# A change to a kernel

A Trainium2 kernel in raw Bass. Each change is traced through the code before it is run; then its result is given, and at the end why.

## The inputs

From the reference program:

~~~python
kernel_name = 'mk_gnn_preln_d2_gnn_r8_0da2e2'
~~~

The reference program's inputs, by name, type and shape:

~~~text
x: float32 [12500, 32]
src: int32 [200000]
dst: int32 [200000]
edge_attr_3: float32 [200000, 3]
L0_gnn_stn1_w: float32 [125, 1, 64]
L0_gnn_stn1_b: float32 [64]
L0_gnn_stn2_w: float32 [125, 64, 64]
L0_gnn_stn2_b: float32 [64]
L0_gnn_stn3_w: float32 [64, 64]
L0_gnn_stn3_b: float32 [64]
L0_gnn_stn4_w: float32 [64, 3]
L0_gnn_stn4_b: float32 [3]
L0_gnn_conv_w: float32 [125, 32, 32]
L0_gnn_conv_b: float32 [32]
L1_gnn_W_gat: float32 [32, 128]
L1_gnn_attn_l: float32 [4, 32]
L1_gnn_attn_r: float32 [4, 32]
L1_gnn_W_ih: float32 [96, 128]
L1_gnn_W_hh: float32 [96, 32]
L1_gnn_b_ih: float32 [96]
L1_gnn_b_hh: float32 [96]
~~~

## The kernel

This version passes the check below. Parts that the changes do not touch are left out, as marked.

~~~python
from contextlib import ExitStack
import concourse.bass as bass
from concourse import mybir
F32 = mybir.dt.float32
BF16 = mybir.dt.bfloat16
I32 = mybir.dt.int32
U32 = mybir.dt.uint32
ALU = mybir.AluOpType
ACT = mybir.ActivationFunctionType
X = mybir.AxisListType.X
P = 128
N = 12500
E = 200000
NB = -(-N // P)
NP = NB * P
NT = 1568
EP = P * NT
LAST = E - (P - 1) * NT
G = 8
NG = NT // G
WN = 4
NW = P // WN
NQ = NW // G
SPREADS = 4
ROW = 8
EPS = 1e-5
FEAT = 32
HID = 64
K = 125
HEADS = 4
BIG = 1e30
BT = 18
BANKS = 4
KEEP = 20
BROWS = BT * P
# ... lines 36 to 41 left out
GW = FEAT + HEADS
RUN = 40
BLANK = 14
AT_RING = 4
AT_SLOT = 8
AT_TURNS = NT // (AT_RING * AT_SLOT)
AT_TURN_BITS = (AT_RING * AT_SLOT * P).bit_length() - 1
RING = 4
SET = 7
GW2 = NW // 2
SLOT_OF = (4, 4)
RWORDS = HID + KEEP
def bc(ap, shape):
    return ap.to_broadcast(shape)
class Chain:
    def __init__(self, eng, sem):
        self.eng, self.sem, self.n = eng, sem, 0
# ... lines 59 to 67 left out
    def sem(name):
        return ctx.enter_context(nc.semaphore(name))
    return sb, ps, sem
def constants(nc, c, d, sem):
    ready, chain_sem = sem("const_iota"), sem("const_chain")
    with nc.Block() as block:
# ... lines 74 to 78 left out
        def _(dve):
# ... lines 80 to 89 left out
            half, quarter = P // 2, P // 4
# ... lines 91 to 121 left out
def load_nodes_and_edges(nc, c, d, sem):
    cleared, keys_loaded, attr_loaded, loaded, chain_sem, var_ready, std_ready = (
# ... lines 124 to 126 left out
        sb, _, _ = allocators(nc, ctx)
# ... lines 128 to 183 left out
def count_and_prefix(nc, c, d, sem):
# ... lines 185 to 188 left out
    stored, act_c = sem("cnt_stored"), sem("cnt_sorted")
    with nc.Block() as block, ExitStack() as ctx:
        sb, ps, _ = allocators(nc, ctx)
# ... lines 192 to 211 left out
        need = sb("cnt_need", [1, NB])
# ... lines 213 to 215 left out
        def _(dve):
# ... lines 217 to 225 left out
            def prefix(k, cnt):
# ... lines 227 to 260 left out
            first = turned[0:NB, 0:P].rearrange("p (w n) -> p w n", n=WN)[:, :, 0]
# ... lines 262 to 327 left out
        def _(pe):
# ... lines 329 to 335 left out
            def sums(k, cnt):
# ... lines 337 to 356 left out
        def _(sp):
            sp.wait_ge(off_made, 1)
            sp.dma_start(d.off[0].rearrange("(b w) -> b w", w=NW), off[:, :]).then_inc(stored, 16)
            sp.wait_ge(stored, 16)
            sp.dma_start(starts[0:1, :], d.off[0].rearrange("(a w) -> a w", a=1)).then_inc(stored, 16)
            sp.wait_ge(stored, 32)
            sp.sem_inc(act_c, 1)
def sort_edges(nc, c, d, sem):
# ... lines 365 to 372 left out
    sums = sem("rk_sums")
# ... lines 374 to 376 left out
    pool_turn = sem("rk_pool_turn")
# ... lines 378 to 380 left out
    with nc.Block() as block, ExitStack() as ctx:
        sb, ps, _ = allocators(nc, ctx)
# ... lines 383 to 386 left out
        earlier = sb("rk_earlier", [P, 2, P])
        in_tile, before = sb("rk_in_tile", [P, 2, G]), sb("rk_before", [P, 2, G])
# ... lines 389 to 394 left out
        rows = ps("rk_rows_ps", [P, 2, G, P])
# ... lines 396 to 398 left out
        def _(dve):
# ... lines 400 to 407 left out
            dve.memset(earlier[:, 0, :], 1.0).then_inc(earlier_made, 1)
            dve.tensor_copy(earlier[:, 1, :], c.before[:, :]).then_inc(earlier_made, 1)
            dve.wait_ge(earlier_made, 2)
            dve.sem_inc(sums, 4)
            dve.sem_inc(place_made, 2)
            hots(0, 0)
            with dve.Fori(0, NG // 2) as i:
                for u in range(2):
# ... lines 416 to 420 left out
                    for j in range(G):
                        odd = j % 2
                        dve.scalar_tensor_tensor(
                            junk[:, u, j // 2, odd:2 * odd + 1, :], rows[:, u, j - odd:j + 1, :],
                            c.src[:, bass.ds(g * G + j, 1)], earlier[:, 1 - odd:2, :], ALU.is_equal, ALU.mult,
                            accum_out=in_tile[:, u, j:j + 1]).then_inc(sums, 1)
                        dve.wait_ge(looked, g * G + j + 1)
                        dve.tensor_tensor_reduce(junk_l[:, u, j, :], look[:, j % 2, 0:NB], hi_hot[:, u, j, :], 1.0, 0.0,
                                                 ALU.mult, ALU.add, before[:, u, j:j + 1]).then_inc(sums, 1)
                    dve.wait_ge(sums, (g + 1) * 2 * G + 4)
# ... lines 431 to 434 left out
        def _(sp):
            rows_v = d.rows4[0:EP, :].rearrange("(k p t) w -> k p (t w)", p=P, t=BLANK)
# ... lines 437 to 441 left out
            sp.dma_start(d.rows4[EP:EP + P, :], blank[:, 0, :]).then_inc(blank_stored, 16)
# ... lines 443 to 447 left out
        def _(pe):
# ... lines 449 to 467 left out
            with pe.Fori(0, NG // 2) as i:
                for u in range(2):
                    g = i * 2 + u
                    for k in range(G // 2):
# ... lines 472 to 477 left out
                        for j in (2 * k, 2 * k + 1):
                            pe.wait_ge(sums, g * 2 * G + 2 * j + 2)
# ... lines 480 to 485 left out
        def _(act):
            def take_cols(g, u):
                act.activation(cols[:, u, :], c.src[:, bass.ds(g * G, G)], ACT.Copy).then_inc(cols_made, 1)
# ... lines 489 to 497 left out
            with act.Fori(0, NG // 2) as i:
                for u in range(2):
# ... lines 500 to 503 left out
                    act.activation(rec[:, u, :, :], c.rec[:, bass.ds(g * G, G), :], ACT.Copy).then_inc(rec_ready, 1)
# ... lines 505 to 513 left out
        def _(pool):
# ... lines 515 to 519 left out
            with pool.Fori(0, NG // 2) as i:
                for u in range(2):
# ... lines 522 to 524 left out
                    pool.sem_inc(pool_turn, 1)
# ... lines 526 to 531 left out
def block_loop(eng, passes, body, before=None, end=None):
# ... lines 533 to 541 left out
class Offsets:
    def __init__(self, sb, sem, name, first, n, count):
        self.first, self.count = first, count
        self.now = sb(f"{name}_off_now", [1, n], I32)
        self.ready = sem(f"{name}_off_ready")
        self.taken = sem(f"{name}_off_taken")
    def load(self, sp):
        sp.dma_start(self.now[0:1, :], self.first).then_inc(self.ready, 16)
    def next_pass(self, sp, o):
        sp.wait_ge(self.ready, o + 16)
        sp.sem_inc(self.taken, 1)
    def step(self, dve, o):
# ... lines 554 to 558 left out
def hat_sides(act, c, pos, hat, sides, bend, bent, count, ready):
    for j, knot, scale in ((0, 0, -4.0), (4, 1, 4.0)):
        act.activation(hat[:, :, :, j], pos, ACT.Relu, bias=c.knots[:, knot:knot + 1], scale=scale)
    for k, knot, scale in ((0, 2, -4.0), (1, 3, 4.0)):
        act.activation(sides[:, :, :, k], pos, ACT.Relu, bias=c.knots[:, knot:knot + 1], scale=scale)
    act.activation(bend, pos, ACT.Abs, bias=c.knots[:, 3:4], scale=4.0).then_inc(bent, 1)
    act.wait_ge(bent, count)
    act.activation(hat[:, :, :, 2], bend, ACT.Relu, bias=c.knots[:, 0:1], scale=-1.0).then_inc(ready, 1)
def conv_of_ones(nc, c, d, sem, conv_out):
    loaded = [sem(f"c1_loaded{u}") for u in range(2)]
# ... lines 569 to 578 left out
    kept = sem("c1_kept")
    indexed = sem("c1_indexed")
    sides_made, bent, hats_made = sem("c1_sides"), sem("c1_bent"), sem("c1_hats")
    act_turn = sem("c1_act_turn")
    steps = 3
    half = BT // 2
    with nc.Block() as block, ExitStack() as ctx:
        sb, ps, _ = allocators(nc, ctx)
        rin = sb("c1_rin", [P, 2, BT, ROW])
# ... lines 588 to 594 left out
        sums = sb("c1_sums", [K, 2, P])
        wsb = sb("c1_w", [K, HID])
        offsets = Offsets(sb, sem, "c1", c.block_start[0:1, 0, :], NB, BROWS)
# ... lines 598 to 600 left out
        def _(sp):
            offsets.load(sp)
            sp.dma_start(wsb[:, :], d.stn1_w.rearrange("k i o -> k (i o)")).then_inc(weight_loaded, 16)
            def next_pass(o):
                offsets.next_pass(sp, o)
            def body(b, pair, u):
# ... lines 607 to 609 left out
                sp.dma_start(rin[:, u, :, :], d.rec[bass.ds(off, BROWS), :].rearrange("(p t) w -> p t w", t=BT))\
                    .then_inc(loaded[u], 16)
            block_loop(sp, c.block_passes[:, 0:1], body, before=next_pass)
        @block.vector
        def _(dve):
            dve.memset(conv_out, 0.0).then_inc(cleared, 1)
            dve.memset(keep[:, :, :, :], 0.0).then_inc(cleared, 1)
            dve.memset(c.dst_at[:, NT:NT + RING * max(SLOT_OF)], 0).then_inc(cleared, 1)
            dve.wait_ge(cleared, 3)
            dve.sem_inc(added, 2)
            def body(b, pair, u):
# ... lines 621 to 623 left out
                def make_mark(t):
                    w = slice(t, t + half)
                    dve.tensor_tensor(mark[:, u, w, :], bc(rel[:, w].unsqueeze(2), [P, half, P]),
                                      bc(c.ramp[:, :].unsqueeze(1), [P, half, P]), ALU.is_equal).then_inc(mark_made, 1)
# ... lines 628 to 635 left out
                dve.wait_ge(loaded[u], pair * 16 + 16)
# ... lines 637 to 653 left out
            def next_pass(o):
                dve.wait_ge(kept, o * (NB * 16) + (NB * 16 + 32))
                offsets.step(dve, o)
            block_loop(dve, c.block_passes[:, 0:1], body, end=next_pass)
        @block.tensor
        def _(pe):
            pe.wait_ge(weight_loaded, 16)
            pe.matmul(back[0][0:1, 0:1], c.zeros[:, 0:1], c.zeros[:, 0:1], start=True, stop=True).then_inc(summed, 2)
            def mix(b, item, u):
# ... lines 663 to 666 left out
                pe.matmul(back[u][:, 0:HID], sums[:, u, :], wsb[:, :], start=False, stop=True).then_inc(mixed, 1)
            def body(b, pair, u):
                item = pair * 2 + u
                pe.wait_ge(sums_taken, item + 1)
                for t in range(BT):
                    if t % half == 0:
                        pe.wait_ge(mark_made, item * 2 + t // half + 1)
                        pe.wait_ge(basis_made, item * 2 + t // half + 1)
# ... lines 675 to 682 left out
        def _(act):
            with nc.allow_non_contiguous_dma(reason="one word of each record"):
                act.dma_start(c.dst_at[:, 0:NT].unsqueeze(2), d.rec[0:EP, 1:2].rearrange("(t p) w -> p t w", p=P).bitcast(U32)).then_inc(indexed, 16)
# ... lines 686 to 688 left out
            act.sem_inc(kept, 32)
# ... lines 690 to 693 left out
            def prepare(b, pair, u):
                item = pair * 2 + u
                act.wait_ge(loaded[u], pair * 16 + 16)
                act.wait_ge(kept, item * 16 + 16)
                act.activation(keep[:, u, :, 0:1], rin[:, u, :, 0:1], ACT.Copy).then_inc(copied, 1)
                act.activation(keep[:, u, :, 1:4], rin[:, u, :, 2:5], ACT.Copy).then_inc(copied, 1)
                hat_sides(act, c, rin[:, u, :, 2:5], hat[:, u, :, :, :], sides[:, u, :, :, :], bend[:, u, :, :], bent,
                          item + 1, sides_made)
            def store(b, pair, u):
# ... lines 703 to 705 left out
                act.wait_ge(kept, item * 16 + 32)
                act.sem_inc(act_turn, 1)
                off = act.value_load(offsets.now[0:1, bass.ds(b, 1)], min_val=0, max_val=EP)
                act.dma_start(d.rows[bass.ds(off, BROWS), HID:HID + KEEP].rearrange("(p t) w -> p t w", t=BT),
                              keep[:, u, :, :]).then_inc(kept, 16)
            def take_sums(item, u):
                act.wait_ge(summed, item + 3)
                act.activation(sums[:, u, :], acc[u][:, 0:P], ACT.Copy).then_inc(sums_taken, 1)
            n = act.value_load(c.block_passes[:, 0:1], min_val=1, max_val=EP // BROWS + 1)
            with act.Fori(0, n) as o:
                offsets.next_pass(act, o)
                for u in range(2):
                    prepare(u, o * (NB // 2), u)
                with act.Fori(0, NB // 2 - 1) as h:
                    pair = o * (NB // 2) + h
                    for u in range(2):
                        store(h * 2 + u, pair, u)
                        take_sums(pair * 2 + u, u)
# ... lines 724 to 727 left out
                for u in range(2):
                    store(NB - 2 + u, pair, u)
                    take_sums(pair * 2 + u, u)
                for u in range(2):
                    take(NB - 2 + u, pair * 2 + u, u)
            act.wait_ge(indexed, 16)
def flow_conv(nc, c, d, sem, name, turn, table, width, feats, outs, weight, conv_out, moved):
    first_word = HID - width
    words = width + (KEEP if moved is None else 4)
    src_word = width
    gathered = c.gathered[turn]
    stored = c.stored[turn]
# ... lines 740 to 746 stand in the diff
    spread_made = sem(f"{name}_spread_made")
    summed = sem(f"{name}_summed")
    taken = sem(f"{name}_taken")
    mixed = sem(f"{name}_mixed")
    mixed_taken = sem(f"{name}_mixed_taken")
    turned = sem(f"{name}_turned")
    added = sem(f"{name}_added")
    weight_loaded = sem(f"{name}_weight")
    need_ready = sem(f"{name}_need_ready")
    cleared = sem(f"{name}_cleared")
    pieces = GW2 // 2
    slot = SLOT_OF[turn]
    tiles = RING * slot
    turns, slots = NT // tiles, NT // slot
    loads = 16 * (GW2 if moved is None else GW2 + 1)
    steps = 4 if moved is None else 9
    placed, bent, sides_made = sem(f"{name}_placed"), sem(f"{name}_bent"), sem(f"{name}_sides_made")
    pair = 2 * WN * feats
    half = NB // 2
    bufs = 2 if moved is None else 4
    if moved is None:
        b_loaded, b_neg, b_scaled, b_bent, b_lifted, b_hidden, b_turned, b_copied = (
            sem(f"mt_{x}") for x in ("loaded", "neg", "scaled", "bent", "lifted", "hidden", "turned", "copied"))
        b_pe_turn, b_act_turn = sem("mt_pe_turn"), sem("mt_act_turn")
        b_mixed, b_low, b_opened, b_deep, b_moved, b_rowed, b_stored, b_clear = (
            sem(f"mt_{x}") for x in ("mixed", "low", "opened", "deep", "moved", "rowed", "stored", "clear"))
    with nc.Block() as block, ExitStack() as ctx:
        sb, ps, _ = allocators(nc, ctx)
        ring = sb(f"{name}_ring", [P, RING, slot, width])
        at = sb(f"{name}_at", [P, 2, RING, slot], U32)
        rin = sb(f"{name}_rin", [P, bufs, GW2, words])
        rel = sb(f"{name}_rel", [P, GW2])
        mark = sb(f"{name}_mark", [P, 2, GW2, WN])
        plane = sb(f"{name}_plane", [P, 2, GW2, 5, 5])
        basis = sb(f"{name}_basis_sb", [P, bufs, GW2, 25, 5])
        spread = sb(f"{name}_spread_sb", [P, bufs, GW2, feats, WN])
        sums = sb(f"{name}_sums", [K, feats, 2 * P])
        wsb = sb(f"{name}_w", [K, feats, outs])
        mix_sb = sb(f"{name}_mix_sb", [P, 2 * P])
        need = sb(f"{name}_need", [1, NB], I32)
        strips = P // outs
        stack = {2: c.stack2[:, :], 4: c.stack4[:, :]}[strips]
        offsets = Offsets(sb, sem, name, d.off[0].rearrange("(a w) -> a w", a=1), NB * NW, P)
# ... lines 790 to 792 left out
        if moved is None:
            bias2 = sb("mt_bias2", [P, HID])
            w3, b3, b3_neg = sb("mt_w3", [HID, HID]), sb("mt_b3", [HID, 1]), sb("mt_b3_neg", [HID, 1])
            w4, b4 = sb("mt_w4", [HID, 3]), sb("mt_b4", [1, 3])
            v1, under1, over1, fall1, hid2 = (sb(f"mt_{n}", [P, 2, HID]) for n in ("v1", "under1", "over1", "fall1", "hid2"))
            hid2_t, under2, over2, fall2, hid3 = (sb(f"mt_{n}", [HID, 2 * P]) for n in ("hid2_t", "under2", "over2",
                                                                                     "fall2", "hid3"))
            step = sb("mt_step", [P, 2, 4])
            turn_ps, deep_ps = ps("mt_turn_ps", [P, 512]), ps("mt_deep_ps", [P, 512])
        if moved is not None:
            trow = sb(f"{name}_trow", [P, bufs, GW2 * WN, 4])
            tsel = sb(f"{name}_tsel", [P, GW2, WN, 3])
            pos, tsrc = sb(f"{name}_pos", [P, 2, GW2, 3]), sb(f"{name}_tsrc", [P, GW2, 3])
            sides, bend = sb(f"{name}_sides", [P, 2, GW2, 3, 2]), sb(f"{name}_bend", [P, GW2, 3])
            hat = sb(f"{name}_hat", [P, 2, GW2, 3, 5])
        head = 2 if moved is None else 0
        def earlier(f, i, item, n):
            if moved is None and not (isinstance(i, int) and i < n):
# ... lines 811 to 817 stand in the diff
            def gather_slot(h, u):
                for j in range(slot):
# ... lines 820 to 843 stand in the diff
                turn_of_slots(i * 2 + 1, 1)
                turn_of_slots(i * 2 + 2, 0)
# ... lines 846 to 854 stand in the diff
            if moved is None:
                sp.dma_start(bias2[:, :], broadcast_row(d.stn2_b, HID)).then_inc(b_loaded, 16)
                sp.dma_start(w3[:, :], d.stn3_w).then_inc(b_loaded, 16)
                sp.dma_start(b3[:, :], d.stn3_b.rearrange("(o a) -> o a", a=1)).then_inc(b_loaded, 16)
# ... lines 859 to 895 stand in the diff
            dve.tensor_copy(need[:, :], c.need[:, turn, :]).then_inc(need_ready, 1)
            dve.wait_ge(cleared, 1)
            dve.sem_inc(added, 1)
            dve.sem_inc(spread_made, bufs * pieces)
            if moved is None:
                dve.memset(step[:, :, :], 0.0).then_inc(b_clear, 1)
                dve.wait_ge(b_loaded, 16 * 5)
                dve.tensor_scalar(b3_neg[:, :], b3[:, :], -1.0, None, ALU.mult).then_inc(b_neg, 1)
            def scale(i, item):
                dve.wait_ge(added, item + 2)
                two = bass.ds(i * 2, 2)
                dve.tensor_tensor(v1[:, :, :], conv_out[:, two, :], bc(c.rdeg[:, two].unsqueeze(2), [P, 2, HID]), ALU.mult)\
                    .then_inc(b_scaled, 1)
                dve.wait_ge(b_scaled, item * 2 + 1)
                dve.tensor_tensor(v1[:, :, :], v1[:, :, :], bc(bias2[:, :].unsqueeze(1), [P, 2, HID]), ALU.add)\
                    .then_inc(b_scaled, 1)
            def hide(i, item):
# ... lines 913 to 916 left out
            def deepen(i, item):
# ... lines 918 to 921 left out
            def body(b, item, pair_item, v, q):
                m = item * 2 + q
                r = (v * 2 + q) % bufs
                used = pair_item if bufs == 4 else item
                def after_step(n):
                    dve.wait_ge(seq, m * steps + n)
                def make_spread(*ks):
                    for k in ks:
                        w = slice(k * 2, k * 2 + 2)
                        dve.tensor_tensor(spread[:, r, w, :, :], bc(mark[:, q, w, :].unsqueeze(2), [P, 2, feats, WN]),
                                          bc(rin[:, r, w, 0:feats].unsqueeze(3), [P, 2, feats, WN]), ALU.mult)\
                            .then_inc(spread_made, 1)
                        dve.wait_ge(spread_made, (m + bufs) * pieces + k + 1)
# ... lines 935 to 938 left out
                def make_plane(h):
                    dve.tensor_tensor(plane[:, q, :, :, :], bc(h[:, :, 0, :].unsqueeze(3), [P, GW2, 5, 5]),
                                      bc(h[:, :, 1, :].unsqueeze(2), [P, GW2, 5, 5]), ALU.mult).then_inc(seq, 1)
# ... lines 942 to 950 left out
                dve.wait_ge(loaded[r], (used + 1) * loads)
                dve.wait_ge(summed, m * pieces + pieces)
# ... lines 953 to 965 left out
                dve.tensor_tensor(pos[:, q, :, :], rin[:, r, :, src_word + 1:src_word + 4], rin[:, r, :, feats:feats + 3],
# ... lines 967 to 970 left out
                dve.tensor_tensor(tsel[:, :, :, :].rearrange("p g r k -> p (g r) k"),
                                  bc(mark[:, q, :, :].rearrange("p g r -> p (g r)").unsqueeze(2), [P, GW2 * WN, 3]),
                                  trow[:, r, :, 0:3], ALU.mult).then_inc(seq, 1)
# ... lines 974 to 989 left out
                                         ALU.mult, ALU.add).then_inc(seq, 1)
                make_spread(6)
                after_step(8)
                make_plane(hat[:, q, :, :, :])
                make_spread(7)
                after_step(9)
                make_basis(hat[:, q, :, :, :])
            n = dve.value_load(c.passes[0], min_val=1, max_val=EP // P)
            with dve.Fori(0, n) as o:
                def blocks_of(i):
                    item = o * half + i
# ... lines 1001 to 1015 stand in the diff
                    .then_inc(need_ready, 1)
        @block.tensor
        def _(pe):
            pe.sem_inc(summed, bufs * pieces)
            pe.wait_ge(weight_loaded, 16)
            def turn(i, item):
                pe.wait_ge(b_hidden, item + 1)
                pe.wait_ge(b_rowed, item + 1)
                pe.wait_ge(b_copied, item + 1)
                pe.sem_inc(b_pe_turn, 1)
                for v in range(2):
                    last = pe.transpose(turn_ps[0:HID, v * P:(v + 1) * P], hid2[:, v, :], c.ident[:, :])
                last.then_inc(b_turned, 1)
            def third(i, item):
# ... lines 1030 to 1032 left out
                pe.matmul(deep_ps[0:HID, 0:2 * P], w3[:, :], hid2_t[:, :], start=True, stop=True).then_inc(b_mixed, 1)
# ... lines 1034 to 1041 left out
            if moved is None:
# ... lines 1043 to 1045 left out
            def body(b, item, v, q):
                m = item * 2 + q
                r = (v * 2 + q) % bufs
                for w in range(GW2):
                    pp = q * pieces + w // 2
                    if w % G == 0:
                        pe.wait_ge(basis_made, m * 2 + w // G + 1)
                    if w % 4 == 0:
                        pe.wait_ge(spread_made, (m + bufs) * pieces + w // 2 + 2)
                        pe.wait_ge(taken, item * (2 * pieces) + pp + 2)
# ... lines 1056 to 1060 left out
            def mix_blocks(i, item):
                pe.wait_ge(taken, (item + 1) * (4 * pieces) + BANKS)
# ... lines 1063 to 1079 left out
            with pe.Fori(0, n) as o:
# ... lines 1081 to 1096 left out
                for back_by in (2, 1):
                    for f in (turn, third, shift):
                        earlier(f, half, o * half + half, back_by)
        @block.scalar
        def _(act):
            act.sem_inc(taken, BANKS)
            def lift(i, item):
                act.wait_ge(b_scaled, item * 2 + 2)
                act.activation(under1[:, :, :], v1[:, :, :], ACT.Relu, scale=-1.0).then_inc(b_bent, 1)
                act.activation(over1[:, :, :], v1[:, :, :], ACT.Relu).then_inc(b_lifted, 1)
                act.wait_ge(b_bent, item + 1)
                act.activation(fall1[:, :, :], under1[:, :, :], ACT.Exp, scale=-1.0).then_inc(b_lifted, 1)
            def copy_turned(i, item):
                act.wait_ge(b_turned, item + 2)
                act.activation(hid2_t[:, :], turn_ps[0:HID, 0:2 * P], ACT.Copy).then_inc(b_copied, 1)
            def lift_deep(i, item):
                act.wait_ge(b_mixed, item + 1)
                act.activation(under2[:, :], deep_ps[0:HID, 0:2 * P], ACT.Relu, bias=b3_neg[:, 0:1], scale=-1.0)\
                    .then_inc(b_low, 1)
                act.activation(over2[:, :], deep_ps[0:HID, 0:2 * P], ACT.Relu, bias=b3[:, 0:1]).then_inc(b_opened, 1)
                act.wait_ge(b_low, item + 1)
                act.activation(fall2[:, :], under2[:, :], ACT.Exp, scale=-1.0).then_inc(b_opened, 1)
            def store_rows(i, item):
                act.wait_ge(b_stored, item * 32 + 32)
                act.wait_ge(b_moved, item + 2)
                act.activation(step[:, :, 0:3],
                               turn_ps[:, 2 * P:2 * P + 8].rearrange("p (v k) -> p v k", v=2)[:, :, 0:3], ACT.Copy)\
                    .then_inc(b_rowed, 1)
                act.wait_ge(b_rowed, item + 2)
                rows = bass.ds(i * (2 * P), 2 * P)
                act.dma_start(d.feat_table[rows, FEAT:36].rearrange("(v p) k -> p v k", p=P), step[:, :, :])\
                    .then_inc(b_stored, 16)
                act.dma_start(d.move[rows, :].rearrange("(v p) k -> p v k", p=P), step[:, :, :]).then_inc(b_stored, 16)
            if moved is None:
                act.wait_ge(b_neg, 1)
                act.wait_ge(b_clear, 1)
                act.sem_inc(b_copied, 1)
                act.sem_inc(b_opened, 1)
                act.sem_inc(b_rowed, 1)
# ... lines 1136 to 1141 stand in the diff
                    for pp in range(q * pieces + first, q * pieces + past):
                        act.wait_ge(summed, item * (2 * pieces) + bufs * pieces + pp + 1)
                        at = v * P + pp * 2 * WN
                        act.activation(
                            sums[:, :, at:at + 2 * WN].rearrange("p f (k n) -> p k f n", n=WN),
                            acc[pp % BANKS][:, 0:pair].rearrange("p (k f n) -> p k f n", k=2, n=WN), ACT.Copy)\
                            .then_inc(taken, 1)
                def take_blocks(i):
                    item = o * half + i
                    act.wait_ge(mixed, item + 1)
                    act.activation(mix_sb[0:strips * outs, :], mix[0:strips * outs, 0:2 * P], ACT.Copy)\
                        .then_inc(mixed_taken, 1)
                    act.wait_ge(turned, item + 1)
                    act.activation(conv_out[:, bass.ds(i * 2, 2), :].rearrange("p b o -> p (b o)"), back[:, 0:2 * outs],
                                   ACT.Copy).then_inc(added, 1)
                def make_sides(b, q):
                    if moved is not None:
                        m = (o * NB + b) * 2 + q
                        act.wait_ge(placed, m + 1)
                        hat_sides(act, c, pos[:, q, :, :], hat[:, q, :, :, :], sides[:, q, :, :, :], bend[:, :, :], bent,
                                  m + 1, sides_made)
                def blocks_of(i, last=False):
                    item = o * half + i
                    if moved is not None:
# ... lines 1166 to 1185 stand in the diff
                for i in range(head):
                    blocks_of(i)
                with act.Fori(head, half - 1) as i:
                    blocks_of(i)
                blocks_of(half - 1, last=True)
                for f, back_by in ((copy_turned, 2), (lift_deep, 2), (lift, 1), (store_rows, 2), (copy_turned, 1),
                                   (lift_deep, 1), (store_rows, 1)):
                    earlier(f, half, o * half + half, back_by)
            if moved is None:
                act.wait_ge(b_stored, n * (half * 32) + 32)
                act.sem_inc(b_act_turn, 1)
def broadcast_row(row, n):
    return bc(row.rearrange("(a n) -> a n", a=1), [P, n])
def elu(dve, chain, act_turn, act_done, turn, v, low):
    chain(dve.tensor_scalar(low, v, 0.0, None, ALU.min))
    dve.sem_inc(act_turn, 1)
# ... lines 1202 to 1204 left out
def conv_to_hidden(nc, c, d, sem, name, hid, bias_dram, table):
    loaded, chain_sem = sem(f"{name}_loaded"), sem(f"{name}_chain")
    low_ready, exp_ready, stored, made = (sem(f"{name}_{x}") for x in ("low", "exp", "stored", "made"))
    with nc.Block() as block, ExitStack() as ctx:
        sb, _, _ = allocators(nc, ctx)
        low = sb(f"{name}_low_sb", [P, NB, HID])
        bias = sb(f"{name}_bias", [P, HID])
        @block.sync
        def _(sp):
            sp.dma_start(bias[:, :], broadcast_row(bias_dram, HID)).then_inc(loaded, 16)
            if table is not None:
                sp.wait_ge(made, 1)
                sp.dma_start(node_view(table, HID), hid).then_inc(stored, 16)
                sp.wait_ge(stored, 16)
# ... lines 1219 to 1223 left out
        def _(dve):
# ... lines 1225 to 1228 left out
            dve.wait_ge(loaded, 16)
# ... lines 1230 to 1232 left out
def second_norm(nc, c, d, sem):
    loaded, chain_sem, cleared = sem("n2_loaded"), sem("n2_chain"), sem("n2_cleared")
    var_ready, std_ready, weights_ready, normed, turned, copied, scored, scored_taken = (
        sem(f"n2_{x}") for x in ("var", "std", "weights", "normed", "turned", "copied", "scored", "scored_taken"))
    made, stored = sem("n2_made"), sem("n2_stored")
    full = (N // P) * P
    cols = SET * P
    with nc.Block() as block, ExitStack() as ctx:
        sb, ps, _ = allocators(nc, ctx)
# ... lines 1242 to 1251 left out
        def _(sp):
            sp.dma_start(bias[:, :], broadcast_row(d.conv_b, FEAT)).then_inc(loaded, 16)
            sp.wait_ge(cleared, 1)
            sp.dma_start(c.x[:, 0:N // P, :], d.x[0:full, :].rearrange("(b p) f -> p b f", p=P)).then_inc(loaded, 16)
            sp.dma_start(c.x[0:N - full, NB - 1, :], d.x[full:N, :]).then_inc(loaded, 16)
            sp.dma_start(wg[:, :], d.W_gat).then_inc(loaded, 16)
            for k, a in enumerate((d.attn_l, d.attn_r)):
                sp.dma_start(attn[:, k, :], bc(a.rearrange("(a h) f -> a (h f)", a=1), [FEAT, HEADS * FEAT]))\
                    .then_inc(loaded, 16)
            sp.wait_ge(made, 1)
            sp.dma_start(node_view(d.gat_table, GW), table[:, :, :]).then_inc(stored, 16)
            sp.wait_ge(stored, 16)
# ... lines 1264 to 1289 left out
        def _(dve):
            chain = Chain(dve, chain_sem)
            dve.memset(c.x[:, :, :], 0.0).then_inc(cleared, 1)
            dve.wait_ge(loaded, 96)
# ... lines 1294 to 1312 left out
def attention_flow(nc, c, d, sem, out):
    gathered, stored, run_loaded = c.gathered[2], [sem(f"at_stored{u}") for u in range(AT_RING)], c.run_loaded
    placed = [sem(f"at_placed{u}") for u in range(AT_RING)]
    pool_turn, runs_ready, run_at_made = (sem(f"at_{x}") for x in ("pool_turn", "runs", "run_at"))
    sp_turn, cleared, seq, exp_ready, exp_done = (sem(f"at_{x}") for x in ("sp_turn", "cleared", "seq", "exp_ready",
# ... lines 1318 to 1320 left out
    loaded, wg_cleared, wg_loaded, w_turned, w_copied, both_made, both_copied, w_chain = (
        sem(f"gr_{x}") for x in ("loaded", "wg_cleared", "wg_loaded", "w_turned", "w_copied", "both_made", "both_copied",
# ... lines 1323 to 1330 left out
    with nc.Block() as block, ExitStack() as ctx:
        sb, ps, _ = allocators(nc, ctx)
        ring = sb("at_ring", [P, AT_RING, AT_SLOT, GW])
# ... lines 1334 to 1339 left out
        slots = sb("at_slots", [P, RUN])
# ... lines 1341 to 1345 left out
        sums = sb("at_sums", [P, 2, P])
# ... lines 1347 to 1359 left out
        def _(sp):
            key_v = d.src_key[0:EP, :].rearrange("(s p j) w -> s p (j w)", p=P, j=AT_SLOT)
            rows_v = d.rows4[0:EP, :].rearrange("(s p j) w -> s p (j w)", p=P, j=AT_SLOT)
# ... lines 1363 to 1365 left out
            for u in range(AT_RING):
                load_places(u, u)
                sp.sem_inc(stored[u], 16)
            sp.dma_start(wih[:, :], d.W_ih).then_inc(loaded, 16)
            sp.dma_start(whh[:, :], d.W_hh).then_inc(loaded, 16)
            sp.dma_start(bias[FEAT:FEAT + 1, 0, :], d.b_ih.rearrange("(a f) -> a f", a=1)).then_inc(loaded, 16)
            sp.dma_start(bias[FEAT:FEAT + 1, 1, :], d.b_hh.rearrange("(a f) -> a f", a=1)).then_inc(loaded, 16)
# ... lines 1373 to 1377 left out
            with sp.Fori(0, n) as o:
                sp.wait_ge(pass_begun, o + 1)
                sp.sem_inc(sp_turn, 1)
                with sp.Fori(0, AT_TURNS - 1) as t:
                    for u in range(AT_RING):
                        sp.wait_ge(gathered[u], t * (16 * AT_SLOT) + 16 * AT_SLOT)
                        sp.sem_inc(sp_turn, 1)
                        sp.dma_start(rows_v[bass.ds(t * AT_RING + u, 1), :, :].rearrange("s p w -> (s p) w"),
                                     ring[:, u, :, :].rearrange("p j w -> p (j w)")).then_inc(stored[u], 16)
                        load_places(t * AT_RING + (u + AT_RING), u)
                for u in range(AT_RING):
                    sp.wait_ge(gathered[u], AT_TURNS * 16 * AT_SLOT)
                    sp.sem_inc(sp_turn, 1)
                    sp.dma_start(rows_v[(AT_TURNS - 1) * AT_RING + u, :, :], ring[:, u, :, :].rearrange("p j w -> p (j w)"))\
                        .then_inc(stored[u], 16)
                    load_places(u, u)
                sp.sem_inc(stores_issued, 1)
            for u in range(AT_RING):
                sp.wait_ge(placed[u], n * (AT_TURNS * 16) + 16)
                sp.wait_ge(stored[u], n * (AT_TURNS * 16) + 16)
                sp.sem_inc(sp_turn, 1)
# ... lines 1399 to 1403 left out
        def _(pool):
            def gather_turn(o, t):
                for u in range(AT_RING):
                    pool.wait_ge(placed[u], (o * AT_TURNS + t) * 16 + 16)
                    pool.wait_ge(stored[u], (o * AT_TURNS + t) * 16 + 16)
                    pool.sem_inc(pool_turn, 1)
                    for j in range(AT_SLOT):
                        pool.indirect_dma_start(
                            out=ring[:, u, j, :], out_offset=None, in_=d.gat_table,
                            in_offset=bass.IndirectOffsetOnAxis(ap=place[:, u, j:j + 1], axis=0)).then_inc(gathered[u], 16)
            def load_runs(o, i, turns):
                for u in range(AT_RING):
                    pool.wait_ge(stored[u], (o * AT_TURNS + turns) * 16 + 16)
                    pool.sem_inc(pool_turn, 1)
                for v in range(2):
                    pool.wait_ge(prod_made, (o * (NB // 2) + i) * 2 + v + 1)
                    pool.sem_inc(pool_turn, 1)
                pool.wait_ge(run_at_made, o * (HALF + 1) + i + 1)
                pool.sem_inc(pool_turn, 1)
# ... lines 1423 to 1428 left out
            with pool.Fori(0, n) as o:
                pool.wait_ge(runs_ready, o + 1)
                pool.sem_inc(pool_turn, 1)
# ... lines 1432 to 1440 left out
                for v in range(2):
                    pool.wait_ge(run_loaded[v], NB // 2 * 16)
                    pool.sem_inc(pool_turn, 1)
                for u in range(AT_RING):
                    pool.wait_ge(gathered[u], AT_TURNS * 16 * AT_SLOT)
                    pool.sem_inc(pool_turn, 1)
                pool.wait_ge(runs_ready, o + 2)
                pool.sem_inc(pool_turn, 1)
                pool.wait_ge(stores_issued, o + 1)
                pool.sem_inc(pool_turn, 1)
                pool.inc_swdge_sem(gathered, [AT_TURNS * 16 * AT_SLOT] * AT_RING, mode="sub")
# ... lines 1452 to 1454 left out
        def _(dve):
            dve.memset(c.acc[:, :, :], 0.0).then_inc(cleared, 1)
            dve.memset(top[:, :, :], -1e28).then_inc(cleared, 1)
            dve.tensor_copy(slots[:, :], c.ramp[:, 0:RUN]).then_inc(cleared, 1)
# ... lines 1459 to 1485 left out
            def scale(i, item):
# ... lines 1487 to 1572 left out
            with dve.Fori(0, n) as o:
                dve.wait_ge(pass_begun, o + 1)
                dve.sem_inc(dve_turn, 1)
                def attend(i):
                    for v in range(2):
                        dve.wait_ge(run_loaded[v], i * 16 + 16)
                    dve.tensor_copy(run_at[:, :], runs[:, bass.ds(i * 2 + 2, 2)]).then_inc(run_at_made, 1)
# ... lines 1580 to 1591 left out
                dve.tensor_scalar(runs_f[:, :], runs_f[:, :], float(RUN), float(EP), ALU.add, ALU.min).then_inc(cleared, 1)
# ... lines 1593 to 1678 left out
    d.rows = dram("rows", [EP + TAIL, RWORDS])
    with ExitStack() as top:
        sb, ps, sem = allocators(nc, top)
        c.gathered = [[sem(f"gathered{k}_{u}") for u in range(RING)] for k in range(2)]
        c.gathered.append([sem(f"gathered2_{u}") for u in range(AT_RING)])
        c.run_loaded = [sem(f"run_loaded{v}") for v in range(2)]
        c.stored = [[sem(f"stored{k}_{u}") for u in range(RING)] for k in range(2)]
# ... lines 1686 to 1698 left out
        c.ident, c.before, c.after = sb("ident", [P, P]), sb("before", [P, P]), sb("after", [P, P])
# ... lines 1700 to 1703 left out
        c.passes = [c.pass_count[:, k:k + 1] for k in range(2)]
        c.need, c.dst_at = sb("need", [1, 2, NB], I32), sb("dst_at", [P, NT + RING * max(SLOT_OF)], U32)
# ... lines 1706 to 1708 left out
        c.window_ramp, c.first = sb("window_ramp", [P, NQ, G, WN]), sb("first", [P, NB])
# ... lines 1710 to 1751 left out
~~~

## The check

Each version is built for the chip and then run in the instruction-level simulator with its race detector on. The run must end, and the outputs must be finite and agree with the reference within bounds. A version can fail by a data race, a semaphore race, a deadlock, NaN or inf, wrong values, a read of memory that it has not written, or a refusal by the build. The simulator fills memory that was never written with NaN and refuses most reads of bytes that still belong to an earlier tile.

## Change 1, to the kernel above

~~~diff
--- before.py
+++ after.py
@@ -740,7 +740,7 @@
     at_made = sem(f"{name}_at_made")
     done = sem(f"{name}_done")
     pool_turn = sem(f"{name}_pool_turn")
-    sp_turn = sem(f"{name}_sp_turn")
+    sp_turn, act_turn = sem(f"{name}_sp_turn"), sem(f"{name}_act_turn")
     loaded = [sem(f"{name}_loaded{r}") for r in range(2 if moved is None else 4)]
     seq = sem(f"{name}_seq")
     basis_made = sem(f"{name}_basis_made")
@@ -811,7 +811,6 @@
                 f(i - n, item - n)
         @block.gpsimd
         def _(pool):
-            rows_v = d.rows[0:EP, first_word:HID].rearrange("(t p) w -> p t w", p=P)
             def take_places(t, h):
                 pool.tensor_copy(at[:, h, :, :].rearrange("p u g -> p (u g)"), c.dst_at[:, bass.ds(t * tiles, tiles)])\
                     .then_inc(at_made, 1)
@@ -820,24 +819,16 @@
                     pool.indirect_dma_start(
                         out=ring[:, u, j, :], out_offset=None, in_=table,
                         in_offset=bass.IndirectOffsetOnAxis(ap=at[:, h, u, j:j + 1], axis=0)).then_inc(gathered[u], 16)
-            def store_slot(t, u):
-                pool.wait_ge(gathered[u], t * (16 * slot) + 16 * slot)
-                pool.sem_inc(pool_turn, 1)
-                pool.dma_start(rows_v[:, bass.ds(t * tiles + u * slot, slot), :], ring[:, u, :, :]).then_inc(stored[u], 16)
-            def slot_done(t, u):
-                pool.wait_ge(stored[u], t * 16 + 16)
-                pool.sem_inc(done, 1)
             def turn_of_slots(t, h, first=False, last=False):
                 pool.wait_ge(at_made, t + 1)
                 pool.sem_inc(pool_turn, 1)
                 for u in range(RING):
+                    if not first:
+                        pool.wait_ge(stored[u], t * 16)
+                        pool.sem_inc(pool_turn, 1)
+                    if u == RING - 1 and not last:
+                        take_places(t + 1, 1 - h)
                     gather_slot(h, u)
-                    if u == 2 and not last:
-                        take_places(t + 1, 1 - h)
-                    if not (first and u == 0):
-                        store_slot(t if u else t - 1, (u - 1) % RING)
-                    if not (first and u < 2):
-                        slot_done(t if u >= 2 else t - 1, (u - 2) % RING)
             take_places(0, 0)
             turn_of_slots(0, 0, first=True)
             with pool.Fori(0, (turns - 1) // 2 - (1 if turns % 2 else 0)) as i:
@@ -846,9 +837,6 @@
             if turns % 2:
                 turn_of_slots(turns - 2, 1)
             turn_of_slots(turns - 1, (turns - 1) % 2, last=True)
-            store_slot(turns - 1, RING - 1)
-            slot_done(turns - 1, RING - 2)
-            slot_done(turns - 1, RING - 1)
         @block.sync
         def _(sp):
             offsets.load(sp)
@@ -859,37 +847,14 @@
                 sp.dma_start(w4[:, :], d.stn4_w).then_inc(b_loaded, 16)
                 sp.dma_start(b4[:, :], d.stn4_b.rearrange("(a o) -> a o", a=1)).then_inc(b_loaded, 16)
             sp.dma_start(wsb[:, :, :], weight).then_inc(weight_loaded, 16)
-            def load_windows(o, b, v):
-                landed = sp.value_load(need[0:1, bass.ds(b, 1)], min_val=1, max_val=slots)
-                sp.wait_ge(done, landed)
-                sp.sem_inc(sp_turn, 1)
-                for q in range(2):
-                    r = (v * 2 + q) % bufs
-                    sp.wait_ge(spread_made, (o * NB + b) * (2 * pieces) + (q + 1) * pieces)
-                    for half in range(2):
-                        _, offs = nc.values_load_multi_w_load_instructions(
-                            offsets.now[0:1, bass.ds(b * NW + (q * 2 + half) * G, G)], engines=(sp.engine,),
-                            min_val=0, max_val=EP,
-                            skip_runtime_bounds_check_because="prefix sums of EP counts, kept under EP by a pass's step")
-                        for w in range(G):
-                            sp.dma_start(rin[:, r, half * G + w, :],
-                                         d.rows[bass.ds(offs[w], P), first_word:first_word + words])\
-                                .then_inc(loaded[r], 16)
-                    if moved is not None:
-                        sp.dma_start(trow[:, r, :, :].rearrange("p n k -> p (n k)"),
-                                     bc(moved[bass.ds(b * P + q * GW2 * WN, GW2 * WN), :]
-                                        .rearrange("n k -> (n k)").unsqueeze(0), [P, GW2 * WN * 4]))\
-                            .then_inc(loaded[r], 16)
-            n = sp.value_load(c.passes[0], min_val=1, max_val=EP // P)
-            with sp.Fori(0, n) as o:
-                offsets.next_pass(sp, o)
-                sp.wait_ge(need_ready, o + 1)
-                sp.sem_inc(sp_turn, 1)
-                sp.wait_ge(spread_made, o * (NB * 2 * pieces) + bufs * pieces)
-                sp.sem_inc(sp_turn, 1)
-                with sp.Fori(0, half) as i:
-                    for v in range(2):
-                        load_windows(o, i * 2 + v, v)
+            rows_v = d.rows[0:EP, first_word:HID].rearrange("(t p) w -> p t w", p=P)
+            with sp.Fori(0, turns) as t:
+                for u in range(RING):
+                    sp.wait_ge(gathered[u], t * (16 * slot) + 16 * slot)
+                    sp.sem_inc(sp_turn, 1)
+                    sp.dma_start(rows_v[:, bass.ds(t * tiles + u * slot, slot), :], ring[:, u, :, :]).then_inc(stored[u], 16)
+                    sp.wait_ge(stored[u], t * 16 + 16)
+                    sp.sem_inc(done, 1)
         @block.vector
         def _(dve):
             dve.memset(conv_out, 0.0).then_inc(cleared, 1)
@@ -1001,15 +966,15 @@
                     for v in range(2):
                         for q in range(2):
                             if (v, q) == (1, 0):
-                                earlier(deepen, i, item, 2)
                                 earlier(scale, i, item, 1)
                             body(i * 2 + v, o * NB + i * 2 + v, item, v, q)
+                    earlier(deepen, i, item, 2)
                     earlier(hide, i, item, 1)
                 for i in range(head):
                     blocks_of(i)
                 with dve.Fori(head, half) as i:
                     blocks_of(i)
-                for f, back_by in ((deepen, 2), (scale, 1), (hide, 1), (deepen, 1)):
+                for f, back_by in ((scale, 1), (deepen, 2), (hide, 1), (deepen, 1)):
                     earlier(f, half, o * half + half, back_by)
                 offsets.step(dve, o)
                 dve.tensor_scalar(need[:, :], need[:, :], float(slots), float(slots), ALU.add, ALU.min)\
@@ -1136,6 +1101,33 @@
                 act.sem_inc(b_stored, 32)
             n = act.value_load(c.passes[0], min_val=1, max_val=EP // P)
             with act.Fori(0, n) as o:
+                offsets.next_pass(act, o)
+                act.wait_ge(need_ready, o + 1)
+                act.sem_inc(act_turn, 1)
+                act.wait_ge(spread_made, o * (NB * 2 * pieces) + bufs * pieces)
+                act.sem_inc(act_turn, 1)
+                def load_half(b, v, q):
+                    r = (v * 2 + q) % bufs
+                    if q == 0:
+                        landed = act.value_load(need[0:1, bass.ds(b, 1)], min_val=1, max_val=slots)
+                        act.wait_ge(done, landed)
+                        act.sem_inc(act_turn, 1)
+                    act.wait_ge(spread_made, (o * NB + b) * (2 * pieces) + (q + 1) * pieces)
+                    act.sem_inc(act_turn, 1)
+                    for half_q in range(2):
+                        _, offs = nc.values_load_multi_w_load_instructions(
+                            offsets.now[0:1, bass.ds(b * NW + (q * 2 + half_q) * G, G)], engines=(act.engine,),
+                            min_val=0, max_val=EP,
+                            skip_runtime_bounds_check_because="prefix sums of EP counts, kept under EP by a pass's step")
+                        for w in range(G):
+                            act.dma_start(rin[:, r, half_q * G + w, :],
+                                          d.rows[bass.ds(offs[w], P), first_word:first_word + words])\
+                                .then_inc(loaded[r], 16)
+                    if moved is not None:
+                        act.dma_start(trow[:, r, :, :].rearrange("p n k -> p (n k)"),
+                                      bc(moved[bass.ds(b * P + q * GW2 * WN, GW2 * WN), :]
+                                         .rearrange("n k -> (n k)").unsqueeze(0), [P, GW2 * WN * 4]))\
+                            .then_inc(loaded[r], 16)
                 def take_sums(b, v, q, part=None):
                     item = o * NB + b
                     first, past = (0, pieces) if part is None else (part * pieces // 2, (part + 1) * pieces // 2)
@@ -1166,20 +1158,29 @@
                         for v in range(2):
                             for q in range(2):
                                 take_sums(i * 2 + v, v, q, 0)
+                                if not last:
+                                    load_half(i * 2 + v + 2, v, q)
                                 if not (last and v):
                                     make_sides(i * 2 + v + 1, q)
                                 take_sums(i * 2 + v, v, q, 1)
                         take_blocks(i)
                         return
-                    take_sums(i * 2, 0, 0)
+                    def take_half(v, q):
+                        take_sums(i * 2 + v, v, q, 0)
+                        if not (last and v):
+                            load_half(i * 2 + v + 1, 1 - v, q)
+                        take_sums(i * 2 + v, v, q, 1)
+                    take_half(0, 0)
                     earlier(copy_turned, i, item, 2)
-                    take_sums(i * 2, 0, 1)
+                    take_half(0, 1)
                     earlier(lift_deep, i, item, 2)
-                    take_sums(i * 2 + 1, 1, 0)
                     earlier(lift, i, item, 1)
-                    take_sums(i * 2 + 1, 1, 1)
+                    take_half(1, 0)
+                    take_half(1, 1)
                     earlier(store_rows, i, item, 2)
                     take_blocks(i)
+                for m in range(bufs):
+                    load_half(m // 2, m // 2, m % 2)
                 if moved is not None:
                     for q in range(2):
                         make_sides(0, q)
~~~

### Trace

1. The hunks in order.
- Semaphores: `act_turn` is added beside `sp_turn`.
- Pool: `rows_v`, `store_slot`, `slot_done` leave. `turn_of_slots` waits on `stored[u]` and calls `take_places` at `u == RING - 1`. The tail is dropped.
- SP: `load_windows` and the pass loop go. A store loop over `turns` increments `stored[u]` and `done`.
- DVE: `deepen` moves from before body (1,0) to after body (1,1), and behind `scale` in the tail.
- ACT, pass start: `next_pass`, waits on `need_ready` and `spread_made`, and `load_half`, which writes `rin` and `trow`.
- ACT, blocks: sums are taken in halves with a load between, `lift` moves before (1,0), and a prologue issues `bufs` loads.

2. Constants: NB = 98, `half` = 49, NW = 32, GW2 = 16, `pieces` = 8, `slot` = 4, `tiles` = 16, `turns` = 98, `slots` = 392. `bufs` is 2 when `moved is None`, else 4.

3. Can Pool overwrite a ring slot still being stored? Turn 0 has no wait and the ring is fresh. In turn 1, slot 0 waits `stored[0] >= 16`, reached when the DMA from `ring[:, 0]` of turn 0 ends. Turn 50 waits 800, turn 97 waits 1552. SP's store of (t,u) waits `gathered[u]` at `t * 64 + 64`: 64, 3264, 6272. No further gather into u is issued before that store ends, so only those four gathers can complete the count. The Trainium skill's DMA page says only the full count means landed; each wait here uses the full count.

4. Is `at` overwritten under a gather? `take_places(t + 1, 1 - h)` rewrites the plane that turn t-1 used. It runs at u = 3, after waits for all four `stored[u] >= t*16`; each such store follows its own gathers. Turn 0 writes plane 1, unused so far. The Pool loop does 48 iterations, turns 1 to 96, then 97 with h = 1 and `last=True`. `at_made` reaches 98, as waited. Closed.

5. Does `done` still mean slots landed in order? SP waits `stored[u] >= t*16 + 16`, then `sp.sem_inc(done, 1)`, with u inner and t outer. The values run 1 to 392 in slot order, so `act.wait_ge(done, landed)` with `max_val=slots` covers whole leading slots. The removed Pool tail waited for the last stores; SP now does. The DRAM write and ACT's later read are thus joined by `stored`, SP and `done`.

6. Who writes what ACT now reads? `offsets.now` comes from `offsets.load(sp)`, guarded by `next_pass(act, o)` on `ready`; `taken` still gets one increment per pass from `next_pass`. `need` comes from DVE, guarded by `need_ready >= o + 1`. DVE rewrites both at pass end; its bodies have by then waited `loaded[r]` for DMAs that ACT issued after reading those registers. The body of `step` is left out, but the increments it could see keep their number.

7. Is `rin` reloaded too early? The wait is `(o * NB + b) * 16 + (q + 1) * 8`. With `bufs` = 2 the initial credit is 16, and group m = 2b+q reuses the buffer of m-2: finishing m-2 gives 16 + (m-1)*8 = 16b + 8q + 8. With 4 buffers, 32 + (m-3)*8 gives the same. The `loaded` counts are 256 or 272 per half, and the next load on the same r starts only after DVE has consumed the previous one.

8. Do the loads cover every block? For `moved is None` the prologue issues (0,0), (0,1); block b then loads b+1, with v flipped; `not (last and v)` stops after block 97. Otherwise the prologue issues blocks 0 and 1, block b loads b+2, and `last` (blocks 96, 97) loads nothing. `head` is 2 or 0, and the ACT loop runs to `half - 1`. Each block is loaded once, in the order DVE consumes.

9. Can ACT hang inside a split half? After four pieces of m it waits for all eight spreads of m. DVE's body for m needs `summed >= m*8 + 8`: group m-2, or m-4 with four buffers. ACT has already taken those. The load for m was issued two or four halves earlier. PE may run `BANKS` = 4 pieces ahead, but the spreads do not need PE to do so. In the moved case, DVE needs the hats of m, which `make_sides` issued at half m-2 (halves 0 and 1 in the prologue). `make_sides` for m+2 needs its positions, which need its load: issued at half m-2, or prologue. No cycle there.

10. Can the moved `deepen` close a cycle? Steady trip i: ACT does half (0,0), `copy_turned(i-2)`, half (0,1), `lift_deep(i-2)`, `lift(i-1)`, halves (1,0), (1,1), `store_rows(i-2)`, `take_blocks(i)`. DVE does two bodies, `scale(i-1)`, two bodies, `deepen(i-2)`, `hide(i-1)`. `scale(i-1)` waits `added` from the last trip. `lift` waits that `scale`, which needs only the first two bodies. PE's order in lines 1081-1096 is left out, so suppose `shift(i-2)` stands even before body (1,0). It then waits for `deepen`, behind bodies (1,0) and (1,1). Those need group sums (0,0) and (0,1), and loads issued at halves (0,0) and (0,1), all earlier. `deepen` then gets `lift_deep(i-2)`, already issued. `shift` is free, and ACT's (1,0) sums follow. PE's `turn(i-2)` waits `hide(i-2)`, at the end of DVE trip i-1, whose `lift` ran in ACT trip i-1.

11. Do the moves uncover an overwrite? `hide(i-1)` writes `hid2`, read by `turn(i-2)`. `deepen(i-2)` still precedes `hide`, behind the chain `b_turned`, `b_copied`, `b_mixed` into `lift_deep`; its own wait is left out, but the order is kept. `lift_deep(i-1)` rewrites `under2`, `over2`, `fall2` in the next trip, after half (0,0), whose load waits for spreads that DVE issues after `deepen(i-2)`; `store_rows(i-2)` on `b_moved` lies between too. `lift` moved earlier, but still waits `scale(i-1)`, which follows `hide(i-2)`, the reader of its outputs.

12. Tail: DVE `scale(48)`, `deepen(47)`, `hide(48)`, `deepen(48)`. ACT's `lift_deep(47)` precedes `lift(48)`, and `scale(48)` needs only `take_blocks(48)`. `store_rows(47)` follows `deepen(47)`. `turn(48)` needs `hide(48)` and that store. It ends.

13. Legality: SP and ACT may issue plain DMAs, with no cast; a store has about 512 short runs over 16 engines, far below 65,535 each. `half_q` avoids shadowing `half`. Two more semaphores are created; their total, and ACT's register use over more unrolled loads, cannot be formed from the printed lines.

14. Weighing: no wait is left without its increments, and no buffer loses its guard. The riskiest new access is ACT's early `rin` refill inside a half, closed by `act.wait_ge(spread_made, ...)` in step 7 and free of a cycle by step 9. The remainder is the unseen PE order and the builder's limits. The forecast is a pass.

Verdict before the run: it passes the check (chance of passing: 77 in 100).

### Result

The version passed the check. It also gave the right result on a Trainium2 chip.

## Why change 1 passed

A near version failed with a data race:

~~~text
RaceCondition: Single-core race (core 0)
WRITE(c2_at) without proper synchronization with prior op READ(c2_at) that updates gathered0_3 to 16, but this WRITE only waited on gathered0_3 >= 0.
Prior Instruction I-2397 :  PL DMACopy out=[dt.float32@c2_ring_set+768:[[1024, 128], [1, 64]]] in=[dt.float32@hid_table_set:[[64, 12544], [1, 64]], dt.uint32@c2_at_set+12:[[32, 128], [1, 1]], R[Pool_last_index_2395]] queue=qPoolDynamic mode=Copy oob_is_err=True cce_op=AluOpType.bypass single_packet=False ant_dge_precooked=False  update:S[gathered0_3]+=16
[cut]
~~~

From that version to this one:

~~~diff
--- before.py
+++ after.py
@@ -827,7 +827,7 @@
                         pool.wait_ge(stored[u], t * 16)
                         pool.sem_inc(pool_turn, 1)
+                    if u == RING - 1 and not last:
+                        take_places(t + 1, 1 - h)
                     gather_slot(h, u)
-                    if u == 2 and not last:
-                        take_places(t + 1, 1 - h)
             take_places(0, 0)
             turn_of_slots(0, 0, first=True)
~~~

The place that the near version broke is the rewrite of `at`. `take_places(t + 1, 1 - h)` overwrites the plane whose indices the gathers of turn t-1 read, slot 3 included. Those gathers are DMAs, finished only when their semaphore reaches its full count; the DMA page of the Trainium skill says that only the full count means all data landed.

In this version the rewrite runs at `u == RING - 1`, after `pool.wait_ge(stored[u], t * 16)` for all four slots. SP issues each store only after `sp.wait_ge(gathered[u], t * (16 * slot) + 16 * slot)`, so `stored[3] >= t*16` proves that the slot 3 gathers of turn t-1 have ended.

The near version ran `take_places` at `u == 2`, when Pool had waited for slots 0, 1 and 2 only. Its message fits: I-2397 reads `c2_at_set+12`, which is plane 0, slot 3, j 0, into `c2_ring_set+768` (3 × 4 × 64), and raises `gathered0_3` to 16, while the write had waited for only 0. The printed part of the message does not identify the writing instruction; it is likely `take_places(2, 0)` in turn 1. The rule comes from the code and the message. The near version on a chip: not run.

The trace in hindsight. The forecast was right. Step 4 decided it: it joined the rewrite at u = 3 to all four `stored[u] >= t*16` waits, and each store to its own gathers. Its counts hold: 48 iterations, turns 1 to 96, then 97, and `at_made` reaching 98. Step 14 ranked the `rin` refill as riskiest; the near run points to `at`, which step 4 had already closed. Steps 10 and 11 rested on left-out lines: the PE order and the wait inside `deepen`. The pass settles these, and the semaphore and register doubt of step 13, for this build and run; the right result on the chip is a separate observation.

To carry over. When an index buffer's refill moves within a ring loop, check that every slot whose gathers read the old plane, the last one included, has been waited for through completion before the overwrite.
